# A change to a kernel

A Trainium2 kernel in raw Bass. Each change is traced through the code before it is run; then its result is given, and at the end why.

## The inputs

The reference program's inputs, by name, type and shape:

~~~text
L0_attn_x: float32 [1, 2048, 128]
L0_attn_w_qkv: float32 [128, 384]
L0_attn_w_o: float32 [128, 128]
L0_attn_log_scale: float32 [16]
L0_ffn_w1: float32 [512, 128]
L0_ffn_b1: float32 [512]
L0_ffn_w2: float32 [128, 512]
L0_ffn_b2: float32 [128]
L1_attn_W_q: float32 [128, 128]
L1_attn_W_k: float32 [128, 128]
L1_attn_W_v: float32 [128, 128]
L1_attn_W_o: float32 [128, 128]
L1_ffn_w_gate: int32 [384, 128]
L1_ffn_w_up: int32 [384, 128]
L1_ffn_w_down: int32 [128, 384]
~~~

## The kernel

This version passes the check below. Parts that the changes do not touch are left out, as marked.

~~~python
from contextlib import ExitStack
import numpy as np
import concourse.bass as bass
from concourse import mybir
FP32, BF16, I32 = mybir.dt.float32, mybir.dt.bfloat16, mybir.dt.int32
ALU = mybir.AluOpType
ACT = mybir.ActivationFunctionType
AX = mybir.AxisListType
P = 128
T, D = 2048, 128
H, DH = 16, 8
NT = T // P
BLK = 512
TPB = BLK // P
NB = T // BLK
TPU = 2
NU = NT // TPU
HG = 4
NG = H // HG
ROWS = 64
MROW = 48
VW = 32
# ... lines 23 to 25 left out
SCALE = float(DH) ** -0.5
NEG = -1e30
FIRST = [sum(TPB * (q + 1) for q in range(b)) for b in range(NB + 1)]
STEPS = FIRST[NB]
LEAD = 20
LAG = 2
NSLOT = 16
S_BANKS, E_BANKS, O_BANK, X_BANK = 0, 4, 6, 7
TURNING = (4, 5, 7)
def block_of(step):
    return max(b for b in range(NB) if FIRST[b] <= step)
def rope_frequencies():
    gamma = np.asarray((14.134725142, 21.022039639, 25.01085758, 30.424876126), np.float32)
    inv0 = np.float32(1.0) / (gamma / gamma[0])
    inv1 = np.float32(10000.0) ** (np.float32(-2.0) * np.arange(DH // 2, dtype=np.float32) / np.float32(DH))
# ... lines 41 to 44 left out
class Chain:
    def __init__(self, eng, sem):
        self.eng, self.sem, self.n = eng, sem, 0
# ... lines 48 to 51 left out
    def mark(self, ins):
        self.n += 1
        ins.then_inc(self.sem, 1)
        return self.n
def build(nc, x_in, w_qkv, w_o0, log_scale, w1, b1, w2, b2, w_q, w_k, w_v, w_o1, w_gate, w_up, w_down, out):
    ctx = ExitStack()
    with ctx:
        def sb(name, shape, dt):
            return ctx.enter_context(nc.sbuf_tensor(name, shape, dt))
        def sem(name):
            return ctx.enter_context(nc.semaphore(name))
        X = sb("x_res", [P, NT, D], FP32)
        XN = sb("x_norm", [P, NT, D], FP32)
        ATT = XN
        VX = sb("v_all", [P, NT, H, DH + 1], FP32)
# ... lines 67 to 69 left out
        K2 = sb("k_group", [P, HG, T], BF16)
        Q1 = sb("q_group_max", [P, T], BF16)
        K1 = sb("k_group_max", [P, T], BF16)
        VG = sb("v_group", [P, NT, HG, VW], FP32)
        WORK = sb("work", [P, 11264], FP32)
        SIN = sb("sin", [P, 2, NT, H * DH // 2], FP32)
        COS = sb("cos", [P, 2, NT, H * DH // 2], FP32)
        WQKV = sb("w_qkv_sb", [P, 2, 3 * D], FP32)
        WO = sb("w_o_sb", [P, 2, D], FP32)
        W1T = sb("w1_t", [P, HID0], FP32)
        W2T = sb("w2_t", [P, C0, D], FP32)
        WGT = sb("w_gate_t", [P, HID1], FP32)
        WUT = sb("w_up_t", [P, HID1], FP32)
        WDT = sb("w_down_t", [P, C1, D], FP32)
        B1 = sb("b1_sb", [P, C0], FP32)
        B2 = sb("b2_sb", [P, D], FP32)
        IDF = sb("ident_f", [P, P], FP32)
        IDB = sb("ident_b", [P, P], BF16)
        CM = sb("causal_b", [P, P], BF16)
        STAT = sb("ln_stat", [P, NT, 6], FP32)
# ... lines 90 to 97 left out
        MT = sb("neg_max_rows", [HG * 3, 2, BLK], BF16)
        RD = sb("o_recip", [P, TPB, HG], FP32)
        PS = ctx.enter_context(nc.psum_tensor("ps", [P, 8, 512], FP32))
        def bank(n):
            return PS[:, n, :]
        def bank_bf(n):
            return PS[:, n, :].bitcast(BF16)
        def work(at, n):
            return WORK[:, at:at + n]
        PR = WORK[:, 0:NSLOT * BLK].rearrange("p (s n) -> p s n", s=NSLOT)
        OT = work(NSLOT * BLK, BLK)
        XNT = work(9216, T)
        inv0, inv1 = rope_frequencies()
        ld_x = [sem(f"x_loaded{b}") for b in range(NB)]
        ld_qkv, ld_w, ld_b = sem("w_qkv_loaded"), sem("weights_loaded"), sem("biases_loaded")
        ident_ready, scale_ready, zeroed = sem("ident_ready"), sem("scale_ready"), sem("zeroed")
# ... lines 114 to 118 left out
        POSI = sb("positions_i", [P, NT], I32)
        POSF = sb("positions_f", [P, NT], FP32)
        TH0 = sb("angles_unscaled", [P, NT, DH // 2], FP32)
# ... lines 122 to 125 left out
        TURNED = [[WQKV[:, 1, n * P:(n + 1) * P] for n in range(3)] + [WO[:, 1, :]],
                  [W1T[:, n * P:(n + 1) * P] for n in range(C0)], [W2T[:, n, :] for n in range(C0)],
                  *[[w[:, n, :] for n in range(C1)] for w in WI]]
        def load_inputs(sp):
            for b in range(NB):
                sp.dma_start(X[:, TPB * b:TPB * (b + 1), :],
                             x_in[0, BLK * b:BLK * (b + 1), :].rearrange("(i p) d -> p i d", p=P)).then_inc(ld_x[b], 16)
                if b == 0:
                    sp.dma_start(WQKV[:, 0, :], w_qkv).then_inc(ld_qkv, 16)
# ... lines 135 to 137 left out
            for n, w in enumerate((w_gate, w_up)):
                sp.dma_start(WI[n].bitcast(I32), w.rearrange("(c p) d -> p c d", p=P)).then_inc(ld_w, 16)
            sp.dma_start(WI[2].bitcast(I32), w_down.rearrange("p (c n) -> p c n", c=C1)).then_inc(ld_w, 16)
# ... lines 141 to 143 left out
        def load_biases(act):
            act.dma_start(ESC[:, :], log_scale.rearrange("(a n) -> a n", a=1).broadcast_to([P, H])).then_inc(ld_b, 16)
            act.wait_ge(ld_b, 16)
            act.activation(ESC[:, :], ESC[:, :], ACT.Exp).then_inc(scale_ready, 1)
            act.dma_start(B1[:, :], b1.rearrange("(c p) -> p c", p=P), allow_slow_non_contiguous=True).then_inc(ld_b, 16)
            act.dma_start(B2[:, :], b2.rearrange("(a n) -> a n", a=1).broadcast_to([P, D])).then_inc(ld_b, 16)
        def constants(pool):
            pool.iota(POSI[:, :], pattern=[[P, NT]], base=0, channel_multiplier=1).then_inc(pool_chain, 1)
            for m in (IDF, IDB, CM):
                pool.memset(m[:, :], 0.0).then_inc(pool_chain, 1)
            pool.wait_ge(pool_chain, 4)
            for m in (IDF, IDB):
                pool.affine_select(out=m[:, :], in_=m[:, :], compare_op=ALU.not_equal, fill=1.0,
# ... lines 157 to 166 stand in the diff
                link(eng.tensor_copy(POSF[:, :], POSI[:, :]))
            for f in range(DH // 2):
                ins = eng.tensor_scalar(TH0[:, :, f], POSF[:, :], (inv0, inv1)[layer][f], None, ALU.mult)
                last = link.mark(ins)
            eng.wait_ge(link.sem, last)
            th4 = th.rearrange("p (i h f) -> p i h f", i=NT, h=H)
            t0 = TH0[:, :, :].unsqueeze(2).broadcast_to([P, NT, H, DH // 2])
            if layer == 0:
                eng.wait_ge(scale_ready, 1)
                e = ESC[:, :].unsqueeze(1).unsqueeze(3).broadcast_to([P, NT, H, DH // 2])
                link(eng.tensor_tensor(th4, t0, e, ALU.mult))
# ... lines 178 to 182 left out
        def reduce_angles(dve, link, layer):
            th, k = (v[:, layer].rearrange("p i m -> p (i m)") for v in (SIN, COS))
            dve.wait_ge(turns_ready, layer + 1)
            c1 = 6.28125
            c2 = float(np.float32(np.round((2 * np.pi - c1) * 2 ** 21) / 2 ** 21))
            c3 = float(np.float32(2 * np.pi - c1 - c2))
            for c in (c1, c2, c3):
                link(dve.scalar_tensor_tensor(out=th, in0=k, scalar=-c, in1=th, op0=ALU.mult, op1=ALU.add))
            dve.tensor_scalar(th, th, 3.1415925, -3.1415925, ALU.min, ALU.max).then_inc(theta_ready, 1)
# ... lines 192 to 196 left out
        def cosines(eng, link, layer):
            k = COS[:, layer].rearrange("p i m -> p (i m)")
            eng.wait_ge(sin_ready, 2 * layer + 2)
            link(eng.tensor_tensor(k, k, k, ALU.mult))
            eng.tensor_scalar(k, k, -2.0, 1.0, ALU.mult, ALU.add).then_inc(tables, 1)
        def prepare_weights(dve, link):
            dve.wait_ge(ld_w, 16 * 10)
            for w in WI:
                link(dve.tensor_scalar(w, w.bitcast(I32), float(np.float32(1.0 / 127.0)), None, ALU.mult))
            for n, (s, red) in enumerate(((W1T[:, :].rearrange("p (c n) -> p c n", c=C0), P),
# ... lines 207 to 211 left out
                link(dve.tensor_reduce(al, s, AX.X, ALU.add, apply_absolute_value=True))
# ... lines 213 to 220 left out
        def turn_weights(pe, n):
# ... lines 222 to 224 left out
            if n >= 4:
                pe.wait_ge(w_kept, n - 3)
            for c, src in enumerate(TURNED[n]):
                last = pe.transpose(PS[:, n % 4, c * P:(c + 1) * P], src, IDF[:, :])
            last.then_inc(w_turned, 1)
        def keep_weights(dve, n):
            dve.wait_ge(w_turned, n + 1)
            if n == 0:
                dve.tensor_copy(WQKV[:, 1, :], PS[:, 0, 0:3 * D])
                dve.tensor_copy(WO[:, 1, :], PS[:, 0, 3 * D:4 * D]).then_inc(w_kept, 1)
            else:
# ... lines 236 to 262 stand in the diff
            return last
        def attention(layer):
            L = f"l{layer}_"
            p1_loaded = [sem(f"{L}max_operands{b}") for b in range(NB)]
            p2_loaded = [sem(f"{L}operands{b}") for b in range(NB)]
            m_written = [sem(f"{L}max_rows{b}") for b in range(NB)]
            v_loaded = sem(L + "v_group")
            s_full, s_read = sem(L + "scores_full"), sem(L + "scores_read")
            nm_ready, nm_chain, mp_ready = sem(L + "neg_max"), sem(L + "split_chain"), sem(L + "max_split")
            m_turned, m_kept = sem(L + "max_turned"), sem(L + "max_kept")
            e_full, e_done, masked = sem(L + "exp_in"), sem(L + "exp_done"), sem(L + "masked")
            pv_done, o_kept, o_turned = sem(L + "pv_done"), sem(L + "o_kept"), sem(L + "o_turned")
            recip, normalised = sem(L + "recip"), sem(L + "normalised")
            normed, turned, kept = sem(L + "normed"), sem(L + "xn_turned"), sem(L + "xn_kept")
            var_ready, root_ready = sem(L + "var"), sem(L + "root")
            qkv_ready, qk_kept, v_kept = sem(L + "qkv_ready"), sem(L + "qk_kept"), sem(L + "v_kept")
            chain, rotated, rest1, rest2 = sem(L + "op_chain"), sem(L + "rotated"), sem(L + "rest1"), sem(L + "rest2")
            high, mid, low, doubled = sem(L + "high"), sem(L + "mid"), sem(L + "low"), sem(L + "doubled")
            edge, stacked, stored = sem(L + "edge"), sem(L + "stacked"), sem(L + "stacks_stored")
            QK = work(0, NU * 512).rearrange("p (u t a n) -> p u t a n", u=NU, t=TPU, a=2)
            ROT = [work(4096 + 512 * n, 512) for n in range(2)]
            tmp = [work(5120 + 256 * n, 256).rearrange("p (a t m) -> p t a m", t=TPU, a=2) for n in range(4)]
# ... lines 285 to 290 stand in the diff
                return ASM[u % 2].rearrange("p a t h c -> p (a t h) c")[:, :, DH * n:DH * (n + 1)]
            def part(u, a, n):
                return ASM[u % 2][:, a].rearrange("p t h c -> p (t h) c")[:, :, DH * n:DH * (n + 1)]
            def words(u, a):
                return ASM[u % 2][:, a].rearrange("p t h c -> p (t h) c").bitcast(I32)\
                    .rearrange("p r (n w) -> p r n w", w=DH // 2)
            BESIDE = {3: range(0, 2), 4: range(2, 4), 5: range(4, 6), 6: range(6, 9), 7: range(9, 12)}
# ... lines 298 to 304 stand in the diff
                b = block_of(t)
                c, q = divmod(t - FIRST[b], TPB)
                return b, c, q, (BLK if c < b else P * (q + 1))
            def exp_step(s):
                b = block_of(s)
                kt = s - FIRST[b]
                return b, kt, P * max(0, kt - TPB * b)
            def beside(g, s, nxt):
                return (g, s + LEAD) if s < LEAD else (nxt, s - LEAD) if nxt is not None else None
            def maxima_ended(g, s, nxt, ago):
                t = s + LEAD - ago
# ... lines 316 to 337 left out
            USES = []
# ... lines 339 to 345 left out
            def max_bank(g, b):
                at = FIRST[b + 1] - 1 - LEAD + M_TURN
                return X_BANK if isinstance(g, int) and g == 0 and at < 0 else turning_bank(at, "max", b)
            def out_bank(b):
                return turning_bank(FIRST[b + 1] - 1 + O_TURN, "out", b)
            def bank_free(g, s, kind, n, prev):
                at = USES.index((s, kind, n)) - len(TURNING)
                while True:
                    if at < 0 and prev is None:
                        return e_done, 0
                    s, kind, n = USES[at % len(USES)]
                    before = 0 if at >= 0 else -1
# ... lines 358 to 367 left out
                    at -= len(TURNING)
            with nc.Block() as block:
                @block.sync
                def _(sp):
                    if layer == 0:
                        load_inputs(sp)
                    def load_max(g, b):
                        cols = slice(BLK * b, BLK * (b + 1))
                        for j in range(HG):
                            rows = slice(ROWS * (j % 2), ROWS * (j % 2) + 32)
# ... lines 378 to 381 left out
                    def load_exp(g, b):
                        cols = slice(BLK * b, BLK * (b + 1))
                        for j in range(2):
                            rows = slice(ROWS * j, ROWS * (j + 1))
                            sp.dma_start(K2[rows, j:HG:2, cols], KA[rows, bass.ds(g * 2, 2), cols]).then_inc(p2_loaded[b], 16)
                        sp.dma_start(Q2[:, :, cols], QA[:, bass.ds(g * 2, 2), cols]).then_inc(p2_loaded[b], 16)
                    def write_max(g, b):
                        wait_for(sp, m_kept, g * NB + (b + 1))
                        wait_for(sp, p2_loaded[b], g * 48 + 48)
                        for j in range(HG):
                            at = ROWS * (j % 2) + MROW
                            sp.dma_start(Q2[at:at + 3, j // 2, BLK * b:BLK * (b + 1)], MT[3 * j:3 * j + 3, b % 2, :])\
                              .then_inc(m_written[b], 16)
# ... lines 395 to 403 stand in the diff
                        for b in range(NB):
                            wait_for(sp, s_full, g * (2 * STEPS) + 2 * (FIRST[NB - 1] + TPB * (b + 1)))
                            load_max(g + 1, b)
                        write_max(g, 3)
                        for b in range(NB):
                            wait_for(sp, e_full, g * (4 * STEPS) + 4 * (FIRST[NB - 1] + TPB * (b + 1)))
                            load_exp(g + 1, b)
                            if b < 2:
                                write_max(g + 1, b)
                    write_max(NG - 1, 2)
                    write_max(NG - 1, 3)
# ... lines 415 to 419 left out
                def _(pe):
                    def maxima(g, t, pairs=(0, 1)):
# ... lines 422 to 424 left out
                        at = P * (TPB * b + q)
                        for pair in pairs:
                            wait_for(pe, s_read, g * (2 * STEPS) + (2 * t + pair - 1))
                            for j in (2 * pair, 2 * pair + 1):
                                rows = slice(32 * j, 32 * j + 32)
                                last = pe.matmul(PS[:, S_BANKS + j, 0:w], Q1[rows, at:at + P],
                                                 K1[rows, BLK * c:BLK * c + w], start=True, stop=(c < b))
                            if c == b:
                                for j in (2 * pair, 2 * pair + 1):
                                    last = pe.matmul(PS[:, S_BANKS + j, w - P:w], IDB[:, :], CM[:, :],
                                                     start=False, stop=True)
                            last.then_inc(s_full, 1)
                    def turn_max(g, b, at=None):
                        wait_for(pe, mp_ready, g * NB + (b + 1))
                        if at is None:
                            wait_for(pe, m_kept, b)
                        else:
                            wait_for(pe, *bank_free(*at))
                        for q in range(TPB):
                            last = pe.transpose(bank_bf(max_bank(g, b))[0:3 * HG, q * P:(q + 1) * P],
                                                MP[:, q, :, :].rearrange("p j n -> p (j n)"), IDB[:, :])
                        last.then_inc(m_turned, 1)
                    def scores(g, s, j, prev):
# ... lines 448 to 452 left out
                        pe.matmul(PS[:, turning_bank(s, "exp", j), 0:BLK - q0], K2[:, j, kt * P:(kt + 1) * P],
                                  Q2[:, j // 2, BLK * b + q0:BLK * (b + 1)], start=True, stop=True).then_inc(e_full, 1)
                    def product(g, s):
# ... lines 456 to 462 left out
                        for j in range(HG):
                            last = pe.matmul(PS[VW * j:VW * (j + 1), O_BANK, q0:BLK], VG[:, kt, j, :],
                                             PR[:, (4 * s + j) % NSLOT, 0:BLK - q0],
                                             start=(kt == 0), stop=(kt == TPB * (b + 1) - 1))
                        last.then_inc(pv_done, 1)
                    def turn_output(g, b, at=None):
                        wait_for(pe, o_kept, g * NB + (b + 1))
                        if at is not None:
                            wait_for(pe, *bank_free(*at))
                        for q in range(TPB):
                            last = pe.transpose(PS[:, out_bank(b), q * P:(q + 1) * P], OT[:, q * P:(q + 1) * P], IDF[:, :])
                        last.then_inc(o_turned, 1)
# ... lines 475 to 478 left out
                    def step(g, s, prev, nxt):
                        at = beside(g, s, nxt)
                        scores(g, s, 0, prev)
                        if at:
                            maxima(*at, (0,))
# ... lines 484 to 489 left out
                        if at:
                            maxima(*at, (1,))
# ... lines 492 to 499 left out
                    def turn(b):
                        pe.wait_ge(normed, b + 1)
                        if b >= 2:
                            pe.wait_ge(kept, b - 1)
                        for t in range(TPB):
                            last = pe.transpose(PS[:, O_BANK + b % 2, t * P:(t + 1) * P], XN[:, TPB * b + t, :], IDF[:, :])
                        last.then_inc(turned, 1)
                    def project(u):
                        pe.wait_ge(kept, u // 2 + 1)
                        if u >= 2:
# ... lines 510 to 522 stand in the diff
                                pe.wait_ge(stored, n - 2)
                            for k in range(4):
                                for t in range(TPU):
                                    h = 8 * (f % 2) + 2 * k
                                    last = pe.transpose(
                                        bank_bf(E_BANKS + n % 3)[:, (TPU * k + t) * P:(TPU * k + t + 1) * P],
                                        ASM[u % 2][:, f // 2, t, h:h + 2, :].rearrange("p h c -> p (h c)"), IDB[:, :])
                            last.then_inc(stacked, 1)
                    pe.wait_ge(ident_ready, 3)
# ... lines 532 to 543 stand in the diff
                    for t in BEHIND:
                        lead(0, t)
                    pe.wait_ge(stored, 4 * NU)
                    pe.wait_ge(m_kept, 2)
                    drive(pe, step)
                    for s in range(STEPS - LAG, STEPS):
                        product(NG - 1, s)
                    pe.wait_ge(normalised, NG * NB - 1)
                    pe.wait_ge(m_kept, NG * NB)
                    turn_output(NG - 1, NB - 1)
                @block.vector
                def _(dve):
                    def reduce(g, t):
# ... lines 557 to 559 left out
                        for pair in range(2):
                            wait_for(dve, s_full, g * (2 * STEPS) + (2 * t + pair + 1))
                            dve.tensor_reduce(MX[:, c, q, 2 * pair:2 * pair + 2],
                                              PS[:, S_BANKS + 2 * pair:S_BANKS + 2 * pair + 2, 0:w], AX.X, ALU.max)\
                               .then_inc(s_read, 1)
                        if t in M_END:
                            wait_for(dve, s_read, g * (2 * STEPS) + 2 * (t + 1))
                            wait_for(dve, mp_ready, g * NB + b)
                            dve.tensor_reduce(NM[:, :], MX[:, 0:b + 1, :, :].rearrange("p c q j -> p (q j) c"),
                                              AX.X, ALU.max, negate=True).then_inc(nm_ready, 1)
                    def keep_max(g, b):
# ... lines 571 to 573 left out
                        dve.tensor_copy(MT[:, b % 2, :], bank_bf(max_bank(g, b))[0:3 * HG, 0:BLK]).then_inc(m_kept, 1)
                    def normalise(g, b):
                        wait_for(dve, o_turned, g * NB + (b + 1))
                        o = bank(out_bank(b)).rearrange("p (q j c) -> p q j c", q=TPB, j=HG)
                        dve.reciprocal(RD[:, :, :], o[:, :, :, DH]).then_inc(recip, 1)
                        wait_for(dve, recip, g * NB + (b + 1))
                        dst = ATT[:, TPB * b:TPB * (b + 1), bass.ds(g * (HG * DH), HG * DH)]
                        dve.tensor_tensor(dst.rearrange("p q (j d) -> p q j d", d=DH), o[:, :, :, 0:DH],
                                          RD[:, :, :].unsqueeze(3).broadcast_to([P, TPB, HG, DH]), ALU.mult)\
# ... lines 583 to 587 left out
                    def step(g, s, prev, nxt):
                        if at := beside(g, s, nxt):
                            reduce(*at)
                        if at := maxima_ended(g, s, nxt, M_TURN):
                            keep_max(*at)
                        if at := block_ended(g, s, prev, O_TURN):
                            normalise(*at)
                        if layer == 0 and isinstance(g, int) and g == NG - 1 and s == PREPARE:
# ... lines 596 to 600 left out
                            reduce_angles(dve, weights, 1)
                    def rotate(u):
                        dve.wait_ge(qk_kept, u + 1)
                        x1, x2 = (QK[:, u].rearrange("p t a (m two) -> p t a m two", two=2)[:, :, :, :, n] for n in (0, 1))
                        y1, y2 = (ROT[u % 2].rearrange("p (a t m two) -> p t a m two", a=2, t=TPU, two=2)[:, :, :, :, n]
                                  for n in (0, 1))
                        cos, sin = (v[:, layer, TPU * u:TPU * (u + 1), :].unsqueeze(2).broadcast_to([P, TPU, 2, D // 2])
                                    for v in (COS, SIN))
                        if u >= 1:
                            dve.wait_ge(rotated, u)
                        dve.tensor_tensor(tmp[0], x1, cos, ALU.mult)
                        dve.tensor_tensor(tmp[1], x2, sin, ALU.mult)
                        dve.tensor_tensor(tmp[2], x1, sin, ALU.mult)
                        link(dve.tensor_tensor(tmp[3], x2, cos, ALU.mult))
# ... lines 615 to 629 stand in the diff
                        dve.wait_ge(high, u + 1)
                        dve.tensor_tensor(rows_of(R1), rows_of(ROT[u % 2]), asm_rows(u, 0), ALU.subtract).then_inc(rest1, 1)
                        if u + 1 < NU:
                            rotate(u + 1)
                        dve.wait_ge(mid, u + 1)
                        if u >= 1:
                            dve.wait_ge(low, u)
                        dve.tensor_tensor(rows_of(R2), rows_of(R1), asm_rows(u, 3), ALU.subtract).then_inc(rest2, 1)
                        for t in BESIDE.get(u - 1, ()):
                            lead(0, t)
                    for t in (*BESIDE[NU - 1], *BEHIND):
# ... lines 641 to 644 left out
                def _(act):
                    def keep_output(g, b):
                        wait_for(act, pv_done, g * STEPS + FIRST[b + 1])
                        wait_for(act, o_turned, g * NB + b)
                        act.activation(OT[:, :], bank(O_BANK), ACT.Copy).then_inc(o_kept, 1)
                    def step(g, s, prev, nxt):
                        b, kt, q0 = exp_step(s)
                        wait_for(act, pv_done, g * STEPS + (s - NSLOT // HG + 1))
                        for j in range(HG):
                            e = 4 * s + j
                            wait_for(act, e_full, g * (4 * STEPS) + (e + 1))
                            act.activation(PR[:, e % NSLOT, 0:BLK - q0], PS[:, turning_bank(s, "exp", j), 0:BLK - q0],
                                           ACT.Exp, scale=SCALE).then_inc(e_done, 1)
                            if j == 1 and (at := block_ended(g, s, prev, O_KEEP)):
# ... lines 659 to 665 stand in the diff
                        act.activation(QK[:, u].rearrange("p t a n -> p t (a n)"), PS[:, banks, 0:2 * D], ACT.Copy)\
                           .then_inc(qk_kept, 1)
                        act.activation(VX[:, TPU * u:TPU * (u + 1), :, 0:DH],
                                       PS[:, banks, 2 * D:3 * D].rearrange("p t (h d) -> p t h d", d=DH), ACT.Copy)\
                           .then_inc(v_kept, 1)
                    def store(n):
                        u, f = divmod(n, 4)
                        act.wait_ge(stacked, n + 1)
                        dst = (QA, KA)[f // 2][:, 4 * (f % 2):4 * (f % 2) + 4, TPU * P * u:TPU * P * (u + 1)].bitcast(I32)
                        act.copy(dst, PS[:, E_BANKS + n % 3, :].bitcast(I32).rearrange("p (s n) -> p s n", s=4))\
# ... lines 676 to 697 stand in the diff
                        act.wait_ge(rest1, u + 1)
                        act.activation(asm_rows(u, 3), rows_of(R1), ACT.Copy).then_inc(mid, 1)
                        if u >= 1:
                            store(4 * (u - 1) + 2)
                            store(4 * (u - 1) + 3)
                        act.wait_ge(rest2, u + 1)
                        half = TPU * H
                        act.activation(part(u, 0, 5), rows_of(R2)[:, 0:half, :], ACT.Copy)
                        act.activation(part(u, 1, 4), rows_of(R2)[:, half:, :], ACT.Copy).then_inc(low, 1)
                    for f in range(4):
                        store(4 * (NU - 1) + f)
                    drive(act, step)
                    keep_output(NG - 1, NB - 1)
                @block.gpsimd
                def _(pool):
                    def load_v(g, b):
                        tiles = slice(TPB * b, TPB * (b + 1))
                        pool.tensor_copy(VG[:, tiles, :, 0:DH + 1], VX[:, tiles, bass.ds(g * HG, HG), :]).then_inc(v_loaded, 1)
                    def split_max(g, b):
# ... lines 717 to 731 left out
                    def step(g, s, prev, nxt):
# ... lines 733 to 738 left out
                            wait_for(pool, pv_done, g * STEPS)
                            load_v(g, NB - 1)
                        if kt >= TPB * b:
                            wait_for(pool, e_done, g * (4 * STEPS) + 4 * (s + 1))
                            v = PR[:, 4 * s % NSLOT:4 * s % NSLOT + HG, 0:P]
                            pool.affine_select(out=v, in_=v, compare_op=ALU.is_ge, fill=0.0, base=0,
                                               pattern=[[0, HG], [1, P]], channel_multiplier=-1).then_inc(masked, 1)
                        if at := maxima_ended(g, s, nxt, 0):
                            split_max(*at)
                    if layer == 0:
                        constants(pool)
# ... lines 750 to 763 stand in the diff
                            v = words(u, a)
                            pool.tensor_copy(v[:, :, to, :], v[:, :, 0:1, :].broadcast_to([P, TPU * H, 2, DH // 2]))
                        pool.wait_ge(mid, u + 1)
                        for a, to in ((0, 2), (1, 1)):
                            v = words(u, a)
                            last = pool.tensor_copy(v[:, :, to, :], v[:, :, 3, :])
                        last.then_inc(doubled, 1)
# ... lines 771 to 777 stand in the diff
                        lead(0, t)
                    drive(pool, step)
        def feed_forward(layer):
            L = f"l{layer}_"
            a_turned, a_kept, projected, added = (sem(L + n) for n in ("att_turned", "att_kept", "projected", "added"))
            normed, turned, kept = sem(L + "ff_normed"), sem(L + "ff_turned"), sem(L + "ff_kept")
            hid_full, hid_done, gate_done = sem(L + "hid_full"), sem(L + "hid_done"), sem(L + "gate_done")
            down, chain, stored = sem(L + "down"), sem(L + "ff_chain"), sem(L + "stored")
            var_ready, root_ready = sem(L + "ff_var"), sem(L + "ff_root")
            nh = (C0, C1)[layer]
            AT = work(0, T)
            HT = [work(2048 + 512 * n, 512) for n in range(2 * nh)]
            GT = [work(6144 + 512 * n, 512) for n in range(2)]
            with nc.Block() as block:
                def wo(pe, b):
# ... lines 793 to 795 left out
                    for t in range(TPB):
                        at = P * (TPB * b + t)
                        last = pe.matmul(PS[:, E_BANKS + b % 2, t * P:(t + 1) * P], AT[:, at:at + P], WO[:, layer, :],
                                         start=True, stop=True)
                    last.then_inc(projected, 1)
                def up(pe, b):
                    pe.wait_ge(kept, b + 1)
                    xs = XNT[:, BLK * b:BLK * (b + 1)]
                    for c in range(nh):
                        for k, w in enumerate((W1T,) if layer == 0 else (WGT, WUT)):
# ... lines 806 to 809 left out
                            pe.matmul(bank(n % 4), w[:, c * P:(c + 1) * P], xs, start=True, stop=True).then_inc(hid_full, 1)
                def back(pe, b):
# ... lines 812 to 816 left out
                    for t in range(TPB):
                        for c in range(nh):
                            last = pe.matmul(PS[:, E_BANKS + b % 2, t * P:(t + 1) * P],
                                             HT[nh * (b % 2) + c][:, t * P:(t + 1) * P], w[:, c, :],
                                             start=(c == 0), stop=(c == nh - 1))
                    last.then_inc(down, 1)
                @block.tensor
                def _(pe):
                    for b in range(NB):
                        if b >= 2:
                            pe.wait_ge(a_kept, b - 1)
                        for t in range(TPB):
                            last = pe.transpose(PS[:, O_BANK + b % 2, t * P:(t + 1) * P], ATT[:, TPB * b + t, :], IDF[:, :])
                        last.then_inc(a_turned, 1)
# ... lines 831 to 833 left out
                    for b in range(NB):
                        pe.wait_ge(normed, b + 1)
                        pe.wait_ge(a_kept, NB)
                        if b >= 2:
                            pe.wait_ge(kept, b - 1)
                        for t in range(TPB):
                            last = pe.transpose(PS[:, O_BANK + b % 2, t * P:(t + 1) * P], XN[:, TPB * b + t, :], IDF[:, :])
                        last.then_inc(turned, 1)
                        up(pe, b)
                        if b >= 1:
                            back(pe, b - 1)
                    back(pe, NB - 1)
                @block.scalar
                def _(act):
                    for b in range(NB):
# ... lines 849 to 855 stand in the diff
                    for b in range(NB):
                        act.wait_ge(turned, b + 1)
                        act.activation(XNT[:, BLK * b:BLK * (b + 1)], bank(O_BANK + b % 2), ACT.Copy).then_inc(kept, 1)
                        for c in range(nh):
                            n = nh * b + c
                            if layer == 0:
                                act.wait_ge(hid_full, n + 1)
                                if b >= 2:
                                    act.wait_ge(down, b - 1)
                                act.activation(HT[nh * (b % 2) + c], bank(n % 4), ACT.Gelu, bias=B1[:, c:c + 1])\
                                   .then_inc(hid_done, 1)
                            else:
# ... lines 868 to 870 left out
                                act.activation(GT[n % 2], bank(2 * n % 4), ACT.Silu).then_inc(gate_done, 1)
                def add(dve, link, b):
                    dve.wait_ge(down, b + 1)
                    x = X[:, TPB * b:TPB * (b + 1), :]
                    o = bank(E_BANKS + b % 2).rearrange("p (t d) -> p t d", t=TPB)
                    if layer == 0:
                        tmp = XN[:, TPB * b:TPB * (b + 1), :]
                        link(dve.tensor_tensor(tmp, o, B2[:, :].unsqueeze(1).broadcast_to([P, TPB, D]), ALU.add))
                        dve.tensor_tensor(x, x, tmp, ALU.add).then_inc(added, 1)
                    else:
                        dve.tensor_tensor(x, x, o, ALU.add).then_inc(added, 1)
                @block.vector
                def _(dve):
                    link = Chain(dve, chain)
                    for b in range(NB):
                        dve.wait_ge(projected, b + 1)
                        x = X[:, TPB * b:TPB * (b + 1), :].rearrange("p t d -> p (t d)")
# ... lines 888 to 897 stand in the diff
                        if layer == 1:
                            for c in range(nh):
                                n = nh * b + c
                                dve.wait_ge(gate_done, n + 1)
                                dve.wait_ge(hid_full, 2 * n + 2)
                                if b >= 2:
                                    dve.wait_ge(down, b - 1)
                                dve.tensor_tensor(HT[nh * (b % 2) + c], GT[n % 2], bank((2 * n + 1) % 4), ALU.mult)\
                                   .then_inc(hid_done, 1)
                            if b >= 1:
                                add(dve, link, b - 1)
# ... lines 909 to 913 left out
                def _(sp):
                    if layer == 1:
                        for b in range(NB):
                            sp.wait_ge(added, NB + b + 1)
                            sp.dma_start(out[0, BLK * b:BLK * (b + 1), :].rearrange("(i p) d -> p i d", p=P),
                                         X[:, TPB * b:TPB * (b + 1), :]).then_inc(stored, 16)
                        sp.wait_ge(stored, 16 * NB)
        for layer in range(2):
# ... lines 922 to 926 left out
def kernel(**inputs):
# ... lines 928 to 937 left out
    args.append(nc.dram_tensor("out_x", (1, T, D), _mybir.dt.float32, kind="ExternalOutput").ap())
# ... lines 939 to 941 left out
~~~

## The check

Each version is built for the chip and then run in the instruction-level simulator with its race detector on. The run must end, and the outputs must be finite and agree with the reference within bounds. A version can fail by a data race, a semaphore race, a deadlock, NaN or inf, wrong values, a read of memory that it has not written, or a refusal by the build. The simulator fills memory that was never written with NaN and refuses most reads of bytes that still belong to an earlier tile.

## Change 1, to the kernel above

~~~diff
--- before.py
+++ after.py
@@ -157,10 +157,6 @@
                                    base=0, pattern=[[-1, P]], channel_multiplier=1).then_inc(ident_ready, 1)
             pool.affine_select(out=CM[:, :], in_=CM[:, :], compare_op=ALU.is_ge, fill=NEG,
                                base=0, pattern=[[-1, P]], channel_multiplier=1).then_inc(ident_ready, 1)
-        def zeros(pool):
-            pool.memset(K2[:, :, :].bitcast(I32), 0).then_inc(zeroed, 1)
-            pool.memset(VG[:, :, :, :], 0.0).then_inc(zeroed, 1)
-            pool.memset(VX[:, :, :, DH:DH + 1], 1.0).then_inc(zeroed, 1)
         def angles(eng, link, layer):
             th, k = (v[:, layer].rearrange("p i m -> p (i m)") for v in (SIN, COS))
             if layer == 0:
@@ -236,27 +232,31 @@
                 dst = (W1T[:, :], W2T[:, :, :].rearrange("p c n -> p (c n)"), WGT[:, :], WUT[:, :],
                        WDT[:, :, :].rearrange("p c n -> p (c n)"))[n - 1]
                 dve.tensor_copy(dst, PS[:, n % 4, 0:dst.shape[1]]).then_inc(w_kept, 1)
-        def row_statistics(dve, link, b, var_ready):
-            ts = slice(TPB * b, TPB * (b + 1))
-            for i in range(TPB * b, TPB * (b + 1)):
-                n = link.mark(dve.bn_stats(STAT[:, i, :], X[:, i, :]))
-            for i in range(TPB * b, TPB * (b + 1)):
-                dve.wait_ge(link.sem, n)
+        def row_statistics(dve, link, blocks, var_ready, loaded=None):
+            ts = slice(TPB * blocks[0], TPB * (blocks[-1] + 1))
+            for b in blocks:
+                if loaded:
+                    dve.wait_ge(loaded[b], 16)
+                for i in range(TPB * b, TPB * (b + 1)):
+                    n = link.mark(dve.bn_stats(STAT[:, i, :], X[:, i, :]))
+            dve.wait_ge(link.sem, n)
+            for i in range(ts.start, ts.stop):
                 m = link.mark(dve.bn_aggr(MV[:, i, :], STAT[:, i, :]))
             dve.wait_ge(link.sem, m)
             dve.tensor_scalar(VAR[:, ts], MV[:, ts, 1], EPS, None, ALU.add).then_inc(var_ready, 1)
-        def root(act, b, var_ready, root_ready):
-            ts = slice(TPB * b, TPB * (b + 1))
-            act.wait_ge(var_ready, b + 1)
+        def root(act, n, blocks, var_ready, root_ready):
+            ts = slice(TPB * blocks[0], TPB * (blocks[-1] + 1))
+            act.wait_ge(var_ready, n)
             act.activation(ROOT[:, ts], VAR[:, ts], ACT.Sqrt).then_inc(root_ready, 1)
-        def normalise_rows(dve, link, b, root_ready):
-            ts = slice(TPB * b, TPB * (b + 1))
-            dve.wait_ge(root_ready, b + 1)
+        def invert_roots(dve, link, n, blocks, root_ready):
+            ts = slice(TPB * blocks[0], TPB * (blocks[-1] + 1))
+            dve.wait_ge(root_ready, n)
             link(dve.reciprocal(RSTD[:, ts], ROOT[:, ts]))
             link(dve.tensor_tensor(ROOT[:, ts], RSTD[:, ts], RSTD[:, ts], ALU.mult))
             link(dve.tensor_tensor(ROOT[:, ts], ROOT[:, ts], VAR[:, ts], ALU.mult))
             link(dve.tensor_scalar(ROOT[:, ts], ROOT[:, ts], -0.5, 1.5, ALU.mult, ALU.add))
             link(dve.tensor_tensor(RSTD[:, ts], RSTD[:, ts], ROOT[:, ts], ALU.mult))
+        def normalise_rows(dve, b):
             for i in range(TPB * b, TPB * (b + 1)):
                 last = dve.tensor_scalar(XN[:, i, :], X[:, i, :], MV[:, i, 0:1], RSTD[:, i:i + 1],
                                          ALU.subtract, ALU.mult)
@@ -285,6 +285,7 @@
             R1, R2 = work(6144, 512), work(6656, 512)
             ASM = [work(7168 + 2048 * n, 2048).bitcast(BF16).rearrange("p (a t h c) -> p a t h c", t=TPU, a=2, h=H)
                    for n in range(2)]
+            XNV = VG[:, :, :, :].rearrange("p i j c -> p (i j c)")
             def rows_of(v):
                 return v.rearrange("p (r d) -> p r d", d=DH)
             def asm_rows(u, n):
@@ -298,7 +299,6 @@
             BEHIND = range(12, LEAD)
             M_END = {FIRST[b + 1] - 1: b for b in range(NB)}
             PREPARE = 28
-            ANGLES_AT = 2
             TURN_WEIGHTS = {30: (0,), 35: (1, 2, 3), 36: (4, 5)}
             M_TURN, O_TURN, O_KEEP = 2, 4, 2
             def max_step(t):
@@ -395,9 +395,10 @@
                     for b in range(NB):
                         sp.wait_ge(stored, 8 * (b + 1))
                         load_max(0, b)
+                        if b == NB - 1:
+                            write_max(0, 0)
                         sp.wait_ge(zeroed, 1)
                         load_exp(0, b)
-                    write_max(0, 0)
                     write_max(0, 1)
                     with sp.Fori(0, NG - 1) as g:
                         write_max(g, 2)
@@ -510,13 +511,13 @@
                             pe.wait_ge(v_kept, u - 1)
                         for t in range(TPU):
                             at = P * (TPU * u + t)
-                            last = pe.matmul(PS[:, TPU * (u % 2) + t, 0:3 * D], XNT[:, at:at + P], WQKV[:, layer, :],
+                            last = pe.matmul(PS[:, TPU * (u % 2) + t, 0:3 * D], XNV[:, at:at + P], WQKV[:, layer, :],
                                              start=True, stop=True)
                         last.then_inc(qkv_ready, 1)
                     def stack(u):
                         pe.wait_ge(low, u + 1)
                         pe.wait_ge(doubled, u + 1)
-                        pe.wait_ge(edge, 2 + 2 * min(u, 1))
+                        pe.wait_ge(edge, min(4, 3 + u))
                         for f in range(4):
                             n = 4 * u + f
                             if n >= 3:
@@ -532,12 +533,14 @@
                     turn(0)
                     turn(1)
                     pe.wait_ge(ld_qkv, 16)
-                    for b in range(NB):
-                        project(2 * b)
-                        project(2 * b + 1)
-                        if b + 2 < NB:
-                            turn(b + 2)
+                    project(0)
+                    project(1)
+                    turn(2)
+                    turn(3)
                     for u in range(NU):
+                        if 2 * u + 3 < NU:
+                            project(2 * u + 2)
+                            project(2 * u + 3)
                         stack(u)
                         for t in BESIDE.get(u, ()):
                             lead(0, t)
@@ -615,15 +618,14 @@
                         dve.tensor_tensor(y1, tmp[0], tmp[1], ALU.subtract)
                         dve.tensor_tensor(y2, tmp[2], tmp[3], ALU.add).then_inc(rotated, 1)
                     link = Chain(dve, chain)
-                    for b in range(NB):
-                        if layer == 0:
-                            if b == ANGLES_AT:
-                                reduce_angles(dve, link, 0)
-                            dve.wait_ge(ld_x[b], 16)
-                        row_statistics(dve, link, b, var_ready)
-                        if b >= 1:
-                            normalise_rows(dve, link, b - 1, root_ready).then_inc(normed, 1)
-                    normalise_rows(dve, link, NB - 1, root_ready).then_inc(normed, 1)
+                    row_statistics(dve, link, range(NB), var_ready, ld_x if layer == 0 else None)
+                    if layer == 0:
+                        reduce_angles(dve, link, 0)
+                    invert_roots(dve, link, 1, range(NB), root_ready)
+                    for b in range(NB):
+                        normalise_rows(dve, b).then_inc(normed, 1)
+                    if layer == 0:
+                        cosines(dve, link, 0)
                     dve.wait_ge(tables, layer + 1)
                     rotate(0)
                     for u in range(NU):
@@ -659,7 +661,7 @@
                                 keep_output(*at)
                     def keep_turned(b):
                         act.wait_ge(turned, b + 1)
-                        act.activation(XNT[:, BLK * b:BLK * (b + 1)], bank(O_BANK + b % 2), ACT.Copy).then_inc(kept, 1)
+                        act.activation(XNV[:, BLK * b:BLK * (b + 1)], bank(O_BANK + b % 2), ACT.Copy).then_inc(kept, 1)
                     def keep_qkv(u):
                         act.wait_ge(qkv_ready, u + 1)
                         banks = slice(TPU * (u % 2), TPU * (u % 2) + TPU)
@@ -676,22 +678,24 @@
                            .then_inc(stored, 1)
                     if layer == 0:
                         load_biases(act)
-                    for b in range(NB):
-                        root(act, b, var_ready, root_ready)
+                    root(act, 1, range(NB), var_ready, root_ready)
                     if layer == 0:
                         sines(act, 0)
                     keep_turned(0)
                     keep_turned(1)
-                    for b in range(NB):
-                        keep_qkv(2 * b)
-                        keep_qkv(2 * b + 1)
-                        if b + 2 < NB:
-                            keep_turned(b + 2)
+                    keep_qkv(0)
+                    keep_qkv(1)
+                    keep_turned(2)
                     for u in range(NU):
                         act.wait_ge(rotated, u + 1)
                         if u >= 2:
                             act.wait_ge(stacked, 4 * (u - 1))
                         act.activation(asm_rows(u, 0), rows_of(ROT[u % 2]), ACT.Copy).then_inc(high, 1)
+                        if u == 0:
+                            keep_turned(3)
+                        if 2 * u + 3 < NU:
+                            keep_qkv(2 * u + 2)
+                            keep_qkv(2 * u + 3)
                         if u >= 1:
                             store(4 * (u - 1))
                             store(4 * (u - 1) + 1)
@@ -750,14 +754,14 @@
                         first = Chain(pool, pool_chain)
                         first.n = 4
                         angles(pool, first, 0)
-                        cosines(pool, first, 0)
-                        zeros(pool)
                     for n in range(2):
-                        if n:
-                            pool.wait_ge(qkv_ready, NU)
-                        pool.memset(ASM[n][:, :, :, :, MROW:ROWS], 0.0).then_inc(edge, 1)
-                        pool.wait_ge(edge, 2 * n + 1)
+                        pool.memset(ASM[n].bitcast(I32)[:, :, :, :, MROW // 2:ROWS // 2], 0).then_inc(edge, 1)
+                    for n in range(2):
+                        pool.wait_ge(edge, n + 1)
                         pool.memset(ASM[n][:, 1, :, :, MROW:MROW + 3], 1.0).then_inc(edge, 1)
+                    if layer == 0:
+                        pool.memset(K2[:, :, :].bitcast(I32), 0).then_inc(zeroed, 1)
+                        pool.memset(VX[:, :, :, DH:DH + 1], 1.0).then_inc(zeroed, 1)
                     for u in range(NU):
                         pool.wait_ge(high, u + 1)
                         for a, to in ((0, slice(1, 5, 3)), (1, slice(2, 6, 3))):
@@ -771,7 +775,9 @@
                         for t in BESIDE.get(u - 1, ()):
                             lead(0, t)
                     pool.wait_ge(v_kept, NU)
-                    pool.wait_ge(zeroed, 3)
+                    pool.wait_ge(qkv_ready, NU)
+                    pool.memset(VG[:, :, :, :], 0.0).then_inc(zeroed, 1)
+                    pool.wait_ge(zeroed, 3 + layer)
                     for b in range(NB):
                         load_v(0, b)
                     for t in (*BESIDE[NU - 1], *BEHIND):
@@ -849,7 +855,7 @@
                         act.wait_ge(a_turned, b + 1)
                         act.activation(AT[:, BLK * b:BLK * (b + 1)], bank(O_BANK + b % 2), ACT.Copy).then_inc(a_kept, 1)
                     for b in range(NB):
-                        root(act, b, var_ready, root_ready)
+                        root(act, b + 1, (b,), var_ready, root_ready)
                     if layer == 0:
                         sines(act, 1)
                         act.wait_ge(ld_b, 48)
@@ -888,10 +894,12 @@
                         dve.tensor_tensor(x, x, bank(E_BANKS + b % 2), ALU.add).then_inc(added, 1)
                         dve.wait_ge(added, b + 1)
                         dve.wait_ge(a_turned, b + 1)
-                        row_statistics(dve, link, b, var_ready)
+                        row_statistics(dve, link, (b,), var_ready)
                         if b >= 1:
-                            normalise_rows(dve, link, b - 1, root_ready).then_inc(normed, 1)
-                    normalise_rows(dve, link, NB - 1, root_ready).then_inc(normed, 1)
+                            invert_roots(dve, link, b, (b - 1,), root_ready)
+                            normalise_rows(dve, b - 1).then_inc(normed, 1)
+                    invert_roots(dve, link, NB, (NB - 1,), root_ready)
+                    normalise_rows(dve, NB - 1).then_inc(normed, 1)
                     if layer == 0:
                         cosines(dve, link, 1)
                     for b in range(NB):
~~~

### Trace

1. The hunks, in order.
 - `zeros` is removed; its three memsets (K2, VG, VX ones column, semaphore `zeroed`) move.
 - `row_statistics`, `root` and `normalise_rows` take a list of blocks; `invert_roots` is split off (STAT, MV, VAR, ROOT, RSTD, `var_ready`, `root_ready`).
 - `XNV` is a view of VG; `ANGLES_AT` goes.
 - sync queue: `write_max(0, 0)` moves before `load_exp(0, 3)`.
 - PE: `project` reads XNV; `stack` waits `edge` at `min(4, 3 + u)`; projects 2 to 7 and `turn(3)` are reordered among the stacks (banks 0-3, 4-6, 6-7).
 - DVE: one statistics pass, `reduce_angles` after it, `cosines` on DVE.
 - ACT: `keep_turned` writes XNV; `keep_qkv` 2 to 7 and `keep_turned(3)` enter the unit loop.
 - Pool: `cosines` and `zeros` leave; the ASM memsets are reordered and lose a `qkv_ready` wait; VG is zeroed after `qkv_ready`.
 - `feed_forward`: calls adapted to the new signatures.

2. Does XNV fit, and who owns its bytes? VG is [128, 16, 4, 32], so 16·4·32 = 2048 fp32 per partition, equal to T. ACT writes it in `keep_turned`, PE reads it in `project(u)` after `pe.wait_ge(kept, u // 2 + 1)`. Pool then zeroes it after `pool.wait_ge(qkv_ready, NU)` and runs `load_v` after `zeroed` reaches `3 + layer`. Layer 0 gives K2, VX, VG = 3; layer 1 adds one VG memset = 4. The counts meet.

3. Does the removed `qkv_ready` wait before the ASM[1] memset leave a hazard? ASM[1] covers WORK 9216 to 11264, which was XNT. The attention phase now uses VG instead, so nothing in that phase reads those bytes as XNT. The view is [p, a, t, h, 64] in BF16, 32 words after the bitcast, and 24:32 is columns 48:64. The `edge` values run 1, 2 for the zeros, then 3, 4 for the ones; `stack(0)` needs 3 (ASM[0] ones), `stack(1)` needs 4. These fit.

4. Statistics and tables. DVE marks 16 `bn_stats`, waits for the last, runs 16 `bn_aggr`, then increments `var_ready` once. ACT `root(act, 1, range(NB), ...)` waits for 1 and increments `root_ready` to 1; `invert_roots` waits for 1. `reduce_angles` comes before that wait and needs `turns_ready`, raised on Pool's side after `scale_ready`, which ACT raises in `load_biases` before `root`. `sines(act, 0)` then lets DVE's `cosines` see `sin_ready` 2, and `rotate(0)` follows `tables` 1. The body of `sines` is left out. No cycle shows in the printed lines.

5. PSUM bank 6: `turn(2)` writes it, ACT's `keep_turned(2)` reads it, and `stack(0)` writes it at n = 2 (`E_BANKS + 2`). Could the stack overwrite it early? `stack(0)` waits `low` 1, which ACT raises in unit 0 after `keep_turned(2)` on the same queue. The Trainium skill's PSUM page calls the ScalarE queue strict FIFO, and data reaches PE through `low`. Bank 7 is not in 4..6. This place orders.

6. Now the waits of the interleaved loop, with NU = 8. PE issues: `turn(0)`, `turn(1)`, `project(0)`, `project(1)`, `turn(2)`, `turn(3)`; then u = 0: `project(2)`, `project(3)`, `stack(0)`; then u = 1: `project(4)`, `project(5)`, `stack(1)`.
 ACT issues: `keep_turned(0)`, `(1)`, `keep_qkv(0)`, `(1)`, `keep_turned(2)`; u = 0: `high`, `keep_turned(3)`, `keep_qkv(2)`, `keep_qkv(3)`, `mid`, `low`; u = 1: wait `rotated` 2, `high`, `keep_qkv(4)`, `keep_qkv(5)`, then `store(0)`.

7. Unit 0. `project(2)` needs `v_kept` 1 and `project(3)` needs 2, both from `keep_qkv(0)` and `(1)`. ACT's `keep_turned(3)` needs `turned` 4, already issued by PE; `keep_qkv(2)` needs `qkv_ready` 3 and `keep_qkv(3)` needs 4, supplied by the two projects before `stack(0)`. ACT then raises `mid` and `low` 1. Pool raises `doubled` 1 after `mid` 1. `stack(0)` starts.

8. Inside `stack(0)`, f = 0, 1, 2 give n = 0, 1, 2 and no `stored` wait; `stacked` rises to 3. At f = 3, n = 3: `if n >= 3:` then `pe.wait_ge(stored, n - 2)`, so PE waits for `stored` ≥ 1. Who increments `stored`? The printed increment is in `store`, on ACT, and the first call is `store(0)` in unit 1, `if u >= 1: store(4 * (u - 1))`.

9. Is `store(0)` reachable while PE waits? In ACT unit 1, `if 2 * u + 3 < NU` is 5 < 8, so `keep_qkv(4)` comes first, and its first line is `act.wait_ge(qkv_ready, u + 1)`, that is ≥ 5. So far `qkv_ready` is 4, from `project(0)` to `project(3)`. The fifth increment is the last matmul of `project(4)`, which PE issues at u = 1, after all of `stack(0)`.

10. Could the cycle be broken elsewhere? `rotated` 2 comes from DVE's `rotate(1)`, issued after `rest1` 1 and needing `qk_kept` 2, so ACT does reach `keep_qkv(4)`. `stored` is created per layer as `sem(L + "stacks_stored")`, so no earlier value carries in. PE's wait stands in its own instruction stream ahead of `project(4)`. The skill's TensorE page lets only weight loads move ahead of matmuls in flight, and matmuls stay in program order, so `project(4)` cannot overtake the wait. Thus PE waits for `stored` 1, behind ACT's `keep_qkv(4)`, which waits for `qkv_ready` 5, behind PE's `stack(0)`. The old order had every project issued before the first stack and every `keep_qkv` before the unit loop, so it lacked this edge.

11. Remaining places, briefly. Banks 0-3: the last projects are 6 and 7, issued at u = 2; `lead` into the score banks starts at u = 3, after `stack(3)` has waited `low` 4, which ACT raises after `keep_qkv(7)`. On the sync queue, `write_max(0, 0)` needs `m_kept` 1 and `p2_loaded[0]` 48, and `load_exp(0, 0)` is already issued; the lines of `lead` are left out. Feed-forward counts b + 1, b and NB match their `var_ready` and `root_ready` increments.

12. Weighing. Nothing met earlier in the run shows as a fault: the VG alias, ASM edges, bank 6 and statistics order. The cycle of steps 8 to 10 depends on no timing and occurs in layer 0 at the fourth stack. The forecast is a deadlock, with PE at `stored` ≥ 1 and ACT at `qkv_ready` ≥ 5.

Verdict before the run: it deadlocks (chance of passing: 3 in 100).

### Result

The version deadlocked.

~~~text
DeadlockException: Deadlock detected!
simulate(): machine quiescent with 44 timeline(s) still parked — deadlock:
  core 0 I-3330: parked on SemWait { wait: SyncWait { sync_type: semaphore, id: 161, ant_name: Some("l0_mid"), wait_mode: sem_ge_imm, wait_value: Some(2), wait_reg: None }, receive_overhead_ns: 11 }
  core 0 I-4143: parked on SemWait { wait: SyncWait { sync_type: semaphore, id: 153, ant_name: Some("l0_qkv_ready"), wait_mode: sem_ge_imm, wait_value: Some(5), wait_reg: None }, receive_overhead_ns: 8 }
  core 0 I-504: parked on SemWait { wait: SyncWait { sync_type: semaphore, id: 166, ant_name: Some("l0_stacks_stored"), wait_mode: sem_ge_imm, wait_value: Some(1), wait_reg: None }, receive_overhead_ns: 29 }
[cut]
~~~

## Trying a fix

Steps 8 to 10 found this cycle. The parked `l0_stacks_stored` ≥ 1 is PE in `stack(0)`; `l0_qkv_ready` ≥ 5 is ACT in `keep_qkv(4)`; `l0_mid` ≥ 2 follows behind ACT. The list is cut. Issuing the first two stores before each `keep_qkv` pair breaks it.

~~~diff
--- before.py
+++ after.py
@@ -694,10 +694,10 @@
                         if u == 0:
                             keep_turned(3)
+                        if u >= 1:
+                            store(4 * (u - 1))
+                            store(4 * (u - 1) + 1)
                         if 2 * u + 3 < NU:
                             keep_qkv(2 * u + 2)
                             keep_qkv(2 * u + 3)
-                        if u >= 1:
-                            store(4 * (u - 1))
-                            store(4 * (u - 1) + 1)
                         act.wait_ge(rest1, u + 1)
                         act.activation(asm_rows(u, 3), rows_of(R1), ACT.Copy).then_inc(mid, 1)
~~~

In unit 1, `store(0)` and `store(1)` need only `stacked` 1 and 2, so PE's fourth stack passes and `project(4)` and `project(5)` follow; unit 2 repeats this with `stored` 5. Later units have no `keep_qkv` in between. Semaphore totals, buffers and banks stay the same. The remaining risk is a second fault hidden until now, in the moved `write_max(0, 0)`, the VG alias or the left-out `lead`; the printed waits show none. Chance of passing: 85 in 100.

The patched version passed the check.

The pass confirms that issuing the first two stores before each `keep_qkv` pair breaks the cycle, and that nothing it hid fails in the simulator; the patched version was not run on a chip. What the text of the try calls "PE's fourth stack" is the fourth group of transposes inside `stack(0)`, f = 3, not a fourth call of `stack`. It cures the fault with no added wait and keeps the interleaving. It gives up the early place of `keep_qkv(4)` to `keep_qkv(7)`, now behind two stores. Issuing the next projects before PE's n = 3 wait, and projects 6 and 7 likewise before its n = 7 wait, would also serve, unproven.

## Why change 1 failed

The rule is from the code: each engine's stream stops at its own wait, so two streams must not each hold the other's increment behind such a wait. A chip would hang too (not run): the Trainium skill's page on debugging hangs lists unsatisfiable semaphore waits as a cause. Before the change, every project stood ahead of the first stack and every `keep_qkv` ahead of ACT's unit loop.

The trace in hindsight. Steps 8 to 10 decided the verdict, and they hold. Step 1 lists `turn(3)` and projects 2 and 3 as reordered among the stacks, while the code issues them before the first of them, as step 6 has it. Step 1 also says that `normalise_rows` takes a list of blocks, while its new signature `normalise_rows(dve, b)` takes one block. Step 12 places the cycle at the fourth stack, while it lies inside the first, `stack(0)`, at n = 3, as step 8 has it.

Step 4 rested on left-out lines: the raise of `turns_ready` and the body of `sines`. Step 11 rested in part on the left-out `lead`. The first run parked before `lead`, so that result does not test it; the patched version keeps those lines and passes, which settles them for the simulator alone. The parked `l0_mid` ≥ 2 shows that unit 0 got past its `mid` copy, which settles the table wait of step 4 for layer 0.

To carry over. When work is interleaved into loops on two engines, list each engine's waits in issue order around the first trips and check that no increment stands behind a wait that the other engine can meet only after it. Here the first buffer reuse, n = 3 in `stack(0)`, needed a `store` that ACT had placed behind the next projection.
